# A change to a kernel

A Trainium2 kernel in raw Bass for eight cores. Each change is traced through the code before it is run; then its result is given, and at the end why.

## The inputs

From the reference program:

~~~python
kernel_name = 'mk_seq_preln_d1_jaxref_1024_16c090'
def setup_inputs(seed: int = 0):
    np.random.seed(seed)
    _w = jnp.asarray
    def _L0_attn_setup():
        import jax, jax.numpy as jnp
        import numpy as np
        HEADS = 16
        def fenwick_mask(T):
            m = np.zeros((T, T), dtype=bool)
            for i in range(T):
                j = i + 1
                while j <= T:
                    m[i, j - 1] = True
                    j += j & -j
                step = 1
                while i - step >= 0:
                    m[i, i - step] = True
                    step *= 2
            m &= np.tril(np.ones((T, T), dtype=bool))
            return jnp.asarray(m)
        key = jax.random.key(seed)
        ks = jax.random.split(key, 4)
        B, T, C = (2, 2048, 1024)
        x = jax.random.normal(ks[0], (B, T, C), dtype=jnp.float32)
        W_qkv = jax.random.normal(ks[1], (C, 3 * C), dtype=jnp.float32) * C ** (-0.5)
        b_qkv = jnp.zeros((3 * C,), dtype=jnp.float32)
        W_proj = jax.random.normal(ks[2], (C, C), dtype=jnp.float32) * C ** (-0.5)
        b_proj = jnp.zeros((C,), dtype=jnp.float32)
        return {'x': x, 'W_qkv': W_qkv, 'b_qkv': b_qkv, 'W_proj': W_proj, 'b_proj': b_proj}
    _L0_attn_in = _L0_attn_setup()
    def _L0_ffn_setup():
        import jax, jax.numpy as jnp
        import numpy as np
        D_MODEL = 1024
        M = 64
        INNER = 16
        key = jax.random.key(seed)
        ks = jax.random.split(key, 9)
        def init(k, shape, fan_in):
            bound = 1.0 / np.sqrt(fan_in)
            return jax.random.uniform(k, shape, jnp.float32, -bound, bound)
        x = jax.random.normal(ks[0], (16, 4096, D_MODEL), dtype=jnp.float32)
        Win = init(ks[1], (D_MODEL, M), D_MODEL)
        bin_ = init(ks[2], (M,), D_MODEL)
        W1 = init(ks[3], (M, INNER), 1)
        b1 = init(ks[4], (M, INNER), 1)
        W2 = init(ks[5], (M, INNER), INNER)
        b2 = init(ks[6], (M,), INNER)
        Wout = init(ks[7], (M, D_MODEL), M)
        bout = init(ks[8], (D_MODEL,), M)
        return {'x': x, 'Win': Win, 'bin_': bin_, 'W1': W1, 'b1': b1, 'W2': W2, 'b2': b2, 'Wout': Wout, 'bout': bout}
    _L0_ffn_in = _L0_ffn_setup()
    _d = {
        "L0_attn_x": _L0_attn_in["x"],
        "L0_attn_W_qkv": _L0_attn_in["W_qkv"],
        "L0_attn_b_qkv": _L0_attn_in["b_qkv"],
        "L0_attn_W_proj": _L0_attn_in["W_proj"],
        "L0_attn_b_proj": _L0_attn_in["b_proj"],
        "L0_ffn_Win": _L0_ffn_in["Win"],
        "L0_ffn_bin_": _L0_ffn_in["bin_"],
        "L0_ffn_W1": _L0_ffn_in["W1"],
        "L0_ffn_b1": _L0_ffn_in["b1"],
        "L0_ffn_W2": _L0_ffn_in["W2"],
        "L0_ffn_b2": _L0_ffn_in["b2"],
        "L0_ffn_Wout": _L0_ffn_in["Wout"],
        "L0_ffn_bout": _L0_ffn_in["bout"],
    }
    _x0 = _d["L0_attn_x"]
    _d["L0_attn_x"] = jax.random.normal(jax.random.fold_in(jax.random.key(seed), 1), (16, 2048, 1024), dtype=_x0.dtype)
    del _x0
    return _d
~~~

## The kernel

This version passes the check below. Parts that the changes do not touch are left out, as marked.

~~~python
import contextlib
import numpy as np
import concourse.bass as bass
import concourse.mybir as mybir
from concourse.bass_utils import run_bass_kernel_spmd
F32 = mybir.dt.float32
BF16 = mybir.dt.bfloat16
AF = mybir.ActivationFunctionType
OP = mybir.AluOpType
T, CH, BPC, NCORE = 2048, 256, 2, 8
C, H = 1024, 16
TPC = CH // 128
NCH = T // CH
NDC = C // 128
NIDX = BPC * NCH
NTL = NIDX * TPC
SLOT = 66
VA_W = H * SLOT
HPB = 6
RING = 5
XR = 4
FAR = (1024, 512, 256)
FAR0 = HPB * SLOT
NEG, KEEP = 0.0, 3.0e38
WARM = 32
# ... lines 26 to 38 left out
def qg_of(t):
    return t % (NCH * TPC)
def far_of(t):
    return [o for o in FAR if qg_of(t) * 128 >= o]
FARS = [sum(len(far_of(u)) for u in range(t)) for t in range(NTL + 1)]
FART = [sum(len(far_of(u)) > 0 for u in range(t)) for t in range(NTL + 1)]
FARD = [sum(len(far_of(u)) > 1 for u in range(min(t, NTL - 3))) for t in range(NTL + 1)]
FARV = [sum(len(far_of(u)) + (len(far_of(u)) == 3) for u in range(t)) for t in range(NTL + 1)]
# ... lines 47 to 64 left out
JOBS = pool_jobs()
JOBNO = {j: k for k, j in enumerate(JOBS)}
def build_program():
    nc = bass.Bass("TRN2", target_bir_lowering=False)
    def din(name, shape):
        return nc.dram_tensor(name, shape, F32, kind="ExternalInput").ap()
# ... lines 71 to 80 left out
    d_y = nc.dram_tensor("y", [BPC, T, C], F32, kind="ExternalOutput").ap()
    st = contextlib.ExitStack()
    def sbt(n, w, dt, p=128):
        return st.enter_context(nc.sbuf_tensor(n, [p, w], dt))
    def sem(n):
        return st.enter_context(nc.semaphore("m_" + n))
    def view(t, off, *dims):
        return bass.AP(t, off, [[t.shape[1], 128], *[list(d) for d in dims]])
    with st:
# ... lines 90 to 128 left out
        po = st.enter_context(nc.psum_tensor("p_o", [128, 3 * 512], F32))
        psc = [st.enter_context(nc.psum_tensor(f"p_sc{k}", [128, 512], F32)) for k in range(2)]
        pool3 = [st.enter_context(nc.psum_tensor(f"p_job{k}", [128, 512], F32)) for k in range(3)]
# ... lines 132 to 140 left out
        m_x1, m_q, m_k, m_v = sem("x1"), sem("q"), sem("k"), sem("v")
        m_sc, m_pv, m_fs, m_fa = sem("scores"), sem("pv"), sem("far_scores"), sem("far_added")
        m_pj, m_bp = sem("proj"), sem("bproj_mm")
        m_wi, m_w2, m_wo = sem("win"), sem("w2"), sem("wout")
        m_lv1, m_rs1, m_lv2, m_rs2 = sem("ln1_log"), sem("ln1_rstd"), sem("ln2_log"), sem("ln2_rstd")
        m_x1e, m_qe, m_ve = sem("xT_copied"), sem("q_copied"), sem("v_copied")
        m_exp, m_fx = sem("exp"), sem("far_exp")
        m_wie, m_h, m_w2e = sem("s_copied"), sem("hidden"), sem("g_copied")
        m_const, m_w2x, m_bvt, m_bpd = sem("const"), sem("w2_expanded"), sem("bv_columns"), sem("bproj_summed")
        m_bs1, m_mv1, m_n1 = sem("ln1_bn"), sem("ln1_mv"), sem("ln1_norm")
        m_bs2, m_mv2, m_n2 = sem("ln2_bn"), sem("ln2_mv"), sem("ln2_norm")
        m_ke, m_pad, m_e = sem("k_copied"), sem("q_padded"), sem("far_qk")
        m_qz = [sem(f"q_padded_in{i}") for i in range(TPC)]
        m_fd = sem("far_sets_added")
        m_mask, m_rc, m_on = sem("masked"), sem("o_recip"), sem("o_norm")
        m_r1, m_r2 = sem("resid1"), sem("resid2")
        m_ltr, m_lta, m_ltd, m_hd = sem("last_tr"), sem("last_act"), sem("last_dve"), sem("hidden_dve")
        m_xb, m_fv = sem("x_bias"), sem("far_values")
        nc.const_aps.register(F32, -8.0, cst[:, 0:1])
        nc.const_aps.register(F32, 1e-5, cst[:, 1:2])
        nc.const_aps.register(F32, 0.0, cst[:, 2:3])
        def x_tile(c, i):
            o = ((c % XR) * TPC + i) * C
            return xbuf[:, o:o + C]
        def x_half(t, g):
            o = ((t // TPC % XR) * TPC + t % TPC) * C + g * 512
            return xbuf[:, o:o + 512]
        def vslot(t):
            return (t % (RING * TPC)) * VA_W
        def far_set(t, j, w0, w):
            if t < NTL - 3 or t % 2 == 0:
                return tmp[:, j * VA_W + w0:j * VA_W + w0 + w]
            return (bpb[:, :].bitcast(BF16), xn1, xT)[j][:, w0:w0 + w]
        def kcol(dc, t):
            return dc * RING * CH + (t % (RING * TPC)) * 128
        def copied(job):
            k, c, j = job
            if k in ("Q", "K"):
                return (m_qe if k == "Q" else m_ke), 8 * c + 2 * j + 2
            if k == "PJ":
                return m_r1, 4 * c + j + 1
            if k == "BP":
                return m_bpd, j + 1
            s, per = {"X1": (m_x1e, 2), "V": (m_ve, 4), "WI": (m_wie, 1),
                      "W2": (m_w2e, 1), "WO": (m_r2, 4)}[k]
            return s, per * c + j + 1
        def bank_of(k, c, j):
            return pool3[JOBNO[(k, c, j)] % 3]
# ... lines 189 to 191 left out
            def dram(d, c, i):
                r = (c % NCH) * CH + i * 128
                return d[c // NCH, r:r + 128, :]
            def load_x(c, i):
                if c >= XR:
                    sp.wait_ge(m_dy[c % XR][i], 16 * (c // XR))
                sp.dma_start(x_tile(c, i), dram(d_x, c, i)).then_inc(m_dx[c % XR][i], 16)
            def store_y(c, i):
                sp.wait_ge(m_r2, 4 * c + 2 * i + 2)
                sp.dma_start(dram(d_y, c, i), x_tile(c, i)).then_inc(m_dy[c % XR][i], 16)
# ... lines 202 to 213 left out
            def x1_t(c, i):
                sp.wait_ge(m_n1, 2 * c + i + 1)
                if i == 0:
                    sp.wait_ge(m_v, 4 * (c - 1))
                sp.dma_start_transpose(view(xT, (c % 2) * NDC * CH + i * 128, (CH, NDC), (1, 128)),
                                       xn1[:, i * C:(i + 1) * C]).then_inc(m_x1t[i], 16)
            def x2_t(c, i):
                sp.wait_ge(m_n2, 2 * c + i + 1)
                if c:
                    sp.wait_ge(m_wi, c)
                else:
                    sp.wait_ge(m_bp, 2)
                sp.dma_start_transpose(view(xT2, i * 128, (CH, NDC), (1, 128)),
                                       xn2[:, i * C:(i + 1) * C]).then_inc(m_x2t[i], 16)
            def o_t(t):
                sp.wait_ge(m_on, t + 1)
                if t:
                    sp.wait_ge(m_pj, 2 * t)
                sp.dma_start_transpose(view(oT, 0, (128, NDC), (1, 128)), obuf[:, 0:C]).then_inc(m_ott, 16)
            def pad_q(c, i):
                z0 = i * NDC * 256
                sp.wait_ge(m_qe, 8 * c + 8)
                sp.wait_ge(m_sc, 8 * (TPC * (c - 1) + i + 1))
                for k in range(2):
                    p = slice(64 * k, 64 * k + 64)
                    dst = qZ[p, z0:z0 + NDC * 256].rearrange("p (d z q) -> p d z q", d=NDC, z=2)[:, :, k, :]
                    src = qT[p, :].rearrange("p (d i q) -> p d i q", d=NDC, i=TPC)[:, :, i, :]
                    sp.dma_start(dst, src).then_inc(m_qz[i], 16)
# ... lines 242 to 283 left out
        def _(pool):
            def by_dc(d, lo, hi):
                return d.rearrange("(n p) c -> p n c", p=128)[:, :, lo:hi]
            def into(t, wd, lo, hi):
                return t[:, :].rearrange("p (n c) -> p n c", c=wd)[:, :, lo:hi]
# ... lines 289 to 297 left out
            def add_bias(c, i):
                pool.wait_ge(m_n1, 2 * c + i + 1)
                for g in range(4):
                    xq = x_half(TPC * c + i, g // 2)[:, (g % 2) * 256:(g % 2) * 256 + 256]
                    pool.tensor_add(xq, xq, bpb[:, g * 256:(g + 1) * 256]).then_inc(m_xb)
            def far_values(t):
                offs = far_of(t)
                for j, o in enumerate(offs):
                    if j == 0:
# ... lines 307 to 317 left out
                    for g in range(4):
                        w0 = g * 4 * SLOT
                        pool.tensor_mul(far_set(t, j, w0, 4 * SLOT), vaug[:, v0 + w0:v0 + w0 + 4 * SLOT],
                                        view(sct, (t % TPC) * 48 + j * 16 + 4 * g, (1, 4), (0, SLOT))).then_inc(m_fv)
                if len(offs) == 3:
                    for g in range(4):
                        w0 = g * 4 * SLOT
                        if g == 0 and t < NTL - 3:
                            pool.wait_ge(m_fd, FARD[t + 1])
                        pool.wait_ge(m_fv, 4 * FARV[t] + 9 + g)
                        pool.tensor_add(far_set(t, 0, w0, 4 * SLOT), far_set(t, 0, w0, 4 * SLOT),
                                        far_set(t, 2, w0, 4 * SLOT)).then_inc(m_fv)
            pool.wait_ge(m_bpd, 2)
            for i in range(TPC):
# ... lines 332 to 342 left out
        def _(dve):
            def ln1_stats(c, i):
                dve.wait_ge(m_dx[c % XR][i], 16 * (c // XR + 1))
                for g in range(2):
                    dve.bn_stats(bs1[:, 12 * i + 6 * g:12 * i + 6 * g + 6],
                                 x_half(TPC * c + i, g)).then_inc(m_bs1)
                dve.wait_ge(m_bs1, 4 * c + 2 * i + 2)
                dve.bn_aggr(mv1[:, 2 * i:2 * i + 2], bs1[:, 12 * i:12 * i + 12]).then_inc(m_mv1)
            def ln1_norm(c, i):
                dve.wait_ge(m_rs1, c + 1)
                if c in (1, 2):
                    dve.wait_ge(m_x1, 2 * (c - 1) + i + 1)
                if c > 2:
                    dve.wait_ge(m_x1t[i], 16 * (c - 2))
                dve.tensor_scalar(xn1[:, i * C:(i + 1) * C], x_tile(c, i), mv1[:, 2 * i:2 * i + 1],
                                  rs1[:, i:i + 1], OP.subtract, OP.mult).then_inc(m_n1)
            def pad_first(i):
                z0 = i * NDC * 256
                dve.wait_ge(m_qe, 8)
                for k in range(2):
                    p = slice(64 * k, 64 * k + 64)
                    dst = qZ[p, z0:z0 + NDC * 256].rearrange("p (d z q) -> p d z q", d=NDC, z=2)[:, :, k, :]
                    src = qT[p, :].rearrange("p (d i q) -> p d i q", d=NDC, i=TPC)[:, :, i, :]
                    op = dve.tensor_copy(dst, src)
                op.then_inc(m_pad)
            def far_sum(t):
                if FARD[t + 1] == FARD[t]:
                    return
                dve.wait_ge(m_fv, 4 * FARV[t] + 8)
                dve.tensor_tensor(far_set(t, 0, 0, VA_W), far_set(t, 0, 0, VA_W), far_set(t, 1, 0, VA_W),
                                  OP.add).then_inc(m_fd)
            def far_qk(t, j):
                offs = far_of(t)
                if j >= len(offs):
                    return
                e, u = FARS[t] + j, t - offs[j] // 128
                dve.wait_ge(m_qe, 8 * (t // TPC) + 8)
                dve.wait_ge(m_ke, 8 * (u // TPC) + 8)
                if e >= 3:
                    dve.wait_ge(m_fs, e - 2)
                dve.tensor_mul(view(ebuf, (e % 3) * C, (128, NDC), (1, 128)),
                               view(qT, (t % TPC) * 128, (CH, NDC), (1, 128)),
                               view(kT, kcol(0, u), (RING * CH, NDC), (1, 128))).then_inc(m_e)
            def mask_p(s):
                w = 512 if qg_of(s // 8) else 256
                p0 = (s % 4) * 512
                dve.wait_ge(m_exp, s + 1)
                dve.tensor_tensor(pm[:, p0:p0 + w], pm[:, p0:p0 + w], mask[:, 0:w], OP.min).then_inc(m_mask)
            def o_norm(t):
                dve.wait_ge(m_pv, 8 * t + 8)
                if far_of(t):
                    dve.wait_ge(m_fa, FART[t + 1])
                dve.reciprocal(view(rec, 0, (6, 3), (1, 6)), view(po, 64, (512, 3), (SLOT, 6))).then_inc(m_rc)
                dve.wait_ge(m_rc, t + 1)
                if t:
                    dve.wait_ge(m_ott, 16 * t)
                dve.tensor_tensor(view(obuf, 0, (384, 3), (64, 6), (1, 64)),
                                  view(po, 0, (512, 3), (SLOT, 6), (1, 64)),
                                  view(rec, 0, (6, 3), (1, 6), (0, 64)), OP.mult).then_inc(m_on)
            def resid1(t, g):
                c, i = t // TPC, t % TPC
                if g == 0:
                    dve.wait_ge(m_xb, 4 * t + 4)
                dve.wait_ge(m_pj, 2 * t + g + 1)
                dve.tensor_tensor(x_half(t, g), bank_of("PJ", c, 2 * i + g)[:, :], x_half(t, g),
                                  OP.add).then_inc(m_r1)
                dve.wait_ge(m_r1, 2 * t + g + 1)
                dve.bn_stats(bs2[:, 12 * i + 6 * g:12 * i + 6 * g + 6], x_half(t, g)).then_inc(m_bs2)
                if g == 1:
                    dve.wait_ge(m_bs2, 2 * t + 2)
                    dve.bn_aggr(mv2[:, 2 * i:2 * i + 2], bs2[:, 12 * i:12 * i + 12]).then_inc(m_mv2)
            def ln2_norm(t):
                c, i = t // TPC, t % TPC
                dve.wait_ge(m_rs2, t + 1)
                if c:
                    dve.wait_ge(m_x2t[i], 16 * c)
                dve.tensor_scalar(xn2[:, i * C:(i + 1) * C], x_tile(c, i), mv2[:, 2 * i:2 * i + 1],
                                  rs2[:, i:i + 1], OP.subtract, OP.mult).then_inc(m_n2)
            def resid2(c, j):
                dve.wait_ge(m_wo, 4 * c + j + 1)
                h = x_half(TPC * c + j // 2, j % 2)
                dve.tensor_tensor(h, bank_of("WO", c, j)[:, :], h, OP.add).then_inc(m_r2)
            dve.memset(cst[:, 0:1], -8.0)
            dve.memset(cst[:, 1:2], 1e-5)
            dve.memset(cst[:, 2:3], 0.0).then_inc(m_const)
            for c in range(1):
                for i in range(TPC):
                    ln1_stats(c, i)
                for i in range(TPC):
                    ln1_norm(c, i)
            dve.memset(qZ[:, :], 0.0)
            dve.memset(view(vaug, 64, (SLOT, RING * TPC * H), (1, 1)), 1.0)
            dve.memset(view(vaug, 65, (SLOT, RING * TPC * H), (1, 1)), 0.0)
            dve.memset(view(po, 1024 + 4 * SLOT, (1, 2 * SLOT)), 1.0)
            dve.memset(bo[:, :], 0.0)
            dve.memset(gaug[64:65, :], 1.0).then_inc(m_const)
            dve.wait_ge(m_const, 2)
            dve.memset(bo[0:64, 0:1], 1.0)
            dve.memset(bo[64:128, 1:2], 1.0).then_inc(m_const)
            for i in range(TPC):
                ln1_stats(1, i)
            for i in range(TPC):
                ln1_norm(1, i)
            dve.wait_ge(m_col, 16)
            dve.tensor_copy(view(xT2, 0, (128, NDC), (1, 128)), view(col, BV, (1, NDC), (0, 128))).then_inc(m_bvt)
            pad_first(0)
            pad_first(1)
            dve.wait_ge(m_mk, 16)
            for n in range(NIDX - 1):
                nxt, ahead = n + 1 < NIDX, n + 2 < NIDX
                prev, prev2 = n >= 1, n >= 2
                for s in range(16):
                    if s == 2 and prev:
                        o_norm(TPC * n - 1)
                    if s == 10:
                        o_norm(TPC * n)
                    mask_p(16 * n + s)
                    if s == 0 and prev:
                        ln2_norm(TPC * (n - 1))
                    if s == 3 and n == 0:
                        dve.wait_ge(m_eye, 16)
                        for ic in range(8):
                            w2 = dve.tensor_scalar(w2exp[:, ic * 128:(ic + 1) * 128], eye[:, :],
                                                   col[:, W2C + ic:W2C + ic + 1], None, OP.mult)
                        w2.then_inc(m_w2x)
                    if s == 1 and prev2:
                        resid2(n - 2, 0)
                        resid2(n - 2, 1)
                    if s in (2, 3) and prev2:
                        resid2(n - 2, s)
                    if s == 4:
                        far_sum(TPC * n)
                    if s in (5, 6) and prev:
                        resid1(TPC * n - 1, s - 5)
                    if s == 8 and prev:
                        ln2_norm(TPC * n - 1)
                    if s == 8:
                        far_qk(TPC * (n + 1), 0)
                    if s == 9:
                        far_qk(TPC * (n + 1), 1)
                        far_qk(TPC * (n + 1), 2)
                    if n == 0 and s in (6, 7):
                        ln1_stats(2, s - 6)
                    if n and s in (7, 10) and ahead:
                        ln1_stats(n + 2, (7, 10).index(s))
                    if n == 0 and s in (9, 10):
                        ln1_norm(2, s - 9)
                    if s == 10 and n == 0:
                        dve.wait_ge(m_sm, 16)
                        for g in range(2):
                            dve.wait_ge(m_bp, g + 1)
                            dve.tensor_tensor(bpb[:, g * 512:(g + 1) * 512], bank_of("BP", 0, g)[:, :],
                                              bpb[:, g * 512:(g + 1) * 512], OP.add).then_inc(m_bpd)
                    if s in (11, 12):
                        far_qk(TPC * (n + 1) + 1, s - 11)
                    if n and s in (12, 13) and ahead:
                        ln1_norm(n + 2, s - 12)
                    if s in (13, 14):
                        resid1(TPC * n, s - 13)
                    if s == 14:
                        far_qk(TPC * (n + 1) + 1, 2)
                    if s == 15:
                        far_sum(TPC * n + 1)
            def last_copy(k, dst):
                dve.wait_ge(m_ltr, 2 * k + 2)
                dve.tensor_copy(dst, psc[1][:, :].bitcast(BF16)[:, 0:512].rearrange("p (d q) -> p d q", d=4)).then_inc(m_ltd)
            z, t = NIDX - 1, NTL - 1
            S = 16 * z
            ln2_norm(t - 3)
            resid2(z - 2, 0)
            mask_p(S)
            o_norm(t - 2)
            for s in (1, 2):
                mask_p(S + s)
            resid2(z - 2, 1)
            for s in (3, 4):
                mask_p(S + s)
            resid2(z - 2, 2)
            for s in (5, 6):
                mask_p(S + s)
            resid2(z - 2, 3)
            for s in (7, 8, 9):
                mask_p(S + s)
            o_norm(t - 1)
            for s in (10, 11):
                mask_p(S + s)
            resid1(t - 2, 0)
            for s in (12, 13):
                mask_p(S + s)
            resid1(t - 2, 1)
            for s in (14, 15):
                mask_p(S + s)
            ln2_norm(t - 2)
            o_norm(t)
            resid1(t - 1, 0)
            last_copy(0, view(qT, 512, (128, 4), (1, 128)))
            resid1(t - 1, 1)
            ln2_norm(t - 1)
            resid1(t, 0)
            resid1(t, 1)
            resid2(z - 1, 0)
            ln2_norm(t)
            resid2(z - 1, 1)
            last_copy(1, view(xT2, 4 * CH + 128, (CH, 4), (1, 128)))
            resid2(z - 1, 2)
            resid2(z - 1, 3)
            resid2(z, 0)
            resid2(z, 1)
            dve.wait_ge(m_wie, z + 2)
            for ic in range(4, 8):
                dve.tensor_scalar(hid[:, ic * CH + 128:ic * CH + 256], sdup[:, 128:256], col[:, W1 + ic:W1 + ic + 1],
                                  col[:, B1 + ic:B1 + ic + 1], OP.mult, OP.add).then_inc(m_hd)
            for ic in range(4, 8):
                h = hid[:, ic * CH + 128:ic * CH + 256]
                dve.wait_ge(m_hd, ic - 3)
                dve.tensor_scalar(h, h, 0.0, None, OP.max).then_inc(m_hd)
            resid2(z, 2)
            resid2(z, 3)
        @block.scalar
        def _(act):
            def ln1_rstd(c):
                act.wait_ge(m_mv1, 2 * c + 2)
                act.activation(lv1[:, :], view(mv1, 1, (2, TPC)), AF.Ln, bias=1e-5, scale=1.0).then_inc(m_lv1)
                act.wait_ge(m_lv1, c + 1)
                act.activation(rs1[:, :], lv1[:, :], AF.Exp, bias=0.0, scale=-0.5).then_inc(m_rs1)
            def ln2_rstd(t):
                i = t % TPC
                act.wait_ge(m_mv2, t + 1)
                act.activation(lv2[:, i:i + 1], mv2[:, 2 * i + 1:2 * i + 2], AF.Ln, bias=1e-5,
                               scale=1.0).then_inc(m_lv2)
                act.wait_ge(m_lv2, t + 1)
                act.activation(rs2[:, i:i + 1], lv2[:, i:i + 1], AF.Exp, bias=0.0, scale=-0.5).then_inc(m_rs2)
            def as_bf16(b):
                return b[:, :].bitcast(BF16).rearrange("p (d q) -> p d q", d=NDC)
            def x1_copy(c, i):
                act.wait_ge(m_x1, 2 * c + i + 1)
                act.activation(view(xT, (c % 2) * NDC * CH + i * 128, (CH, NDC), (1, 128)),
                               as_bf16(bank_of("X1", c, i)), AF.Copy).then_inc(m_x1e)
            def q_copy(c, j):
                act.wait_ge(m_q, 4 * c + j + 1)
                if j == 0 and c:
                    act.wait_ge(m_pad, TPC)
                    if c > 1:
                        for i in range(TPC):
                            act.wait_ge(m_qz[i], 32 * (c - 1))
                    if FARS[TPC * c]:
                        act.wait_ge(m_e, FARS[TPC * c])
                for k in range(2):
                    d = 2 * j + k
                    act.activation(qT[:, d * CH:(d + 1) * CH], bank_of("Q", c, j)[:, k * CH:(k + 1) * CH],
                                   AF.Identity, bias=col[:, BQ + d:BQ + d + 1], scale=1.0).then_inc(m_qe)
            def k_copy(c, j):
                act.wait_ge(m_k, 4 * c + j + 1)
                for k in range(2):
                    d = 2 * j + k
                    k0 = kcol(d, TPC * c)
                    act.activation(kT[:, k0:k0 + CH], bank_of("K", c, j)[:, k * CH:(k + 1) * CH], AF.Identity,
                                   bias=col[:, BK + d:BK + d + 1], scale=1.0).then_inc(m_ke)
            def v_copy(c, j):
                i, g = j // 2, j % 2
                t = TPC * c + i
                act.wait_ge(m_v, 4 * c + j + 1)
                if c and FARV[t - TPC]:
                    act.wait_ge(m_fv, 4 * FARV[t - TPC])
                if c and len(far_of(t - TPC)) == 3:
                    act.wait_ge(m_fv, 4 * FARV[t - TPC] + 4)
                act.activation(view(vaug, vslot(t) + g * 8 * SLOT, (SLOT, 8), (1, 64)),
                               view(bank_of("V", c, j), 0, (64, 8), (1, 64)), AF.Copy).then_inc(m_ve)
            def exp_p(s):
                w = 512 if qg_of(s // 8) else 256
                act.wait_ge(m_sc, s + 1)
                if s >= 4:
                    act.wait_ge(m_pv, s - 3)
                act.activation(pm[:, (s % 4) * 512:(s % 4) * 512 + w], psc[s % 2][:, 0:w], AF.Exp,
                               bias=-8.0, scale=0.125).then_inc(m_exp)
            def far_exp(t):
                if not far_of(t):
                    return
                i, w = t % TPC, 16 * len(far_of(t))
                act.wait_ge(m_fs, FARS[t + 1])
                if FARV[t - 1]:
                    act.wait_ge(m_fv, 4 * FARV[t - 1])
                act.activation(sct[:, i * 48:i * 48 + w], po[:, 1024 + FAR0 + i * 48:1024 + FAR0 + i * 48 + w],
                               AF.Exp, bias=-8.0, scale=0.125).then_inc(m_fx)
            def s_copy(c):
                act.wait_ge(m_wi, c + 1)
                act.activation(sdup[:, :], bank_of("WI", c, 0)[:, 0:CH], AF.Identity, bias=col[:, BIN:BIN + 1],
                               scale=1.0).then_inc(m_wie)
            def hidden(c, ic):
                if ic == 0:
                    act.wait_ge(m_wie, c + 1)
                    if c:
                        act.wait_ge(m_w2, c)
                act.activation(hid[:, ic * CH:(ic + 1) * CH], sdup[:, :], AF.Relu, bias=col[:, B1 + ic:B1 + ic + 1],
                               scale=col[:, W1 + ic:W1 + ic + 1]).then_inc(m_h)
            def g_copy(c):
                act.wait_ge(m_w2, c + 1)
                if c:
                    act.wait_ge(m_wo, 4 * c)
                act.activation(gaug[0:64, :], bank_of("W2", c, 0)[0:64, 0:CH], AF.Identity,
                               bias=col[0:64, B2:B2 + 1], scale=1.0).then_inc(m_w2e)
            act.wait_ge(m_const, 1)
            act.wait_ge(m_col, 16)
            ln1_rstd(0)
            for i in range(TPC):
                x1_copy(0, i)
            ln1_rstd(1)
            for j in range(3):
                q_copy(0, j)
            for i in range(TPC):
                x1_copy(1, i)
            q_copy(0, 3)
            for j in range(4):
                q_copy(1, j)
            for j in range(4):
                k_copy(0, j)
            k_copy(1, 0)
            act.wait_ge(m_const, 3)
            for n in range(NIDX - 1):
                nxt, ahead, prev = n + 1 < NIDX, n + 2 < NIDX, n >= 1
                for s in range(16):
                    exp_p(16 * n + s)
                    if n == 0 and s == 1:
                        k_copy(1, 1)
                    if n == 0 and s == 2:
                        v_copy(0, 0)
                        v_copy(0, 1)
                        k_copy(1, 2)
                    if n == 0 and s == 4:
                        k_copy(1, 3)
                    if n == 0 and s in (5, 6):
                        v_copy(0, s - 3)
                    if n == 0 and s in (7, 8, 9):
                        v_copy(1, s - 7)
                    if n == 0 and s == 8:
                        ln1_rstd(2)
                    if s in (0, 1) and nxt and n:
                        k_copy(n + 1, s)
                    if s in (2, 3) and nxt and n:
                        q_copy(n + 1, s - 2)
                    if s == 7 and prev:
                        ln2_rstd(TPC * n - 1)
                    if s in (4, 7) and nxt and n:
                        q_copy(n + 1, 2 + (s == 7))
                    if s in (8, 9) and nxt and n:
                        k_copy(n + 1, s - 6)
                    if s == 10 and nxt and n:
                        v_copy(n + 1, 0)
                    if s == 11 and nxt:
                        far_exp(TPC * (n + 1))
                        if ahead and n:
                            ln1_rstd(n + 2)
                        if n:
                            v_copy(n + 1, 1)
                    if s == 12:
                        if nxt and n:
                            v_copy(n + 1, 2)
                        if prev:
                            s_copy(n - 1)
                    if s in (13, 14) and prev:
                        for ic in range(4 * s - 52, 4 * s - 48):
                            hidden(n - 1, ic)
                    if s == 15:
                        ln2_rstd(TPC * n)
                        if prev:
                            g_copy(n - 1)
                        far_exp(TPC * (n + 1) + 1)
                        if nxt:
                            v_copy(n + 1, 3)
            def last_copy(k, dst):
                act.wait_ge(m_ltr, 2 * k + 1)
                act.activation(dst, psc[0][:, :].bitcast(BF16)[:, 0:512].rearrange("p (d q) -> p d q", d=4),
                               AF.Copy).then_inc(m_lta)
            def s_tile(c, i):
                act.wait_ge(m_wi, c + i + 1)
                act.activation(sdup[:, i * 128:(i + 1) * 128], bank_of("WI", c, i)[:, 0:128], AF.Identity,
                               bias=col[:, BIN:BIN + 1], scale=1.0).then_inc(m_wie)
            def hidden_tile(c, i, ic0, ic1):
                act.wait_ge(m_wie, c + i + 1)
                for ic in range(ic0, ic1):
                    act.activation(hid[:, ic * CH + i * 128:ic * CH + (i + 1) * 128], sdup[:, i * 128:(i + 1) * 128],
                                   AF.Relu, bias=col[:, B1 + ic:B1 + ic + 1],
                                   scale=col[:, W1 + ic:W1 + ic + 1]).then_inc(m_h)
            def g_tile(c, i):
                act.wait_ge(m_w2, c + i + 1)
                act.activation(gaug[0:64, i * 128:(i + 1) * 128], bank_of("W2", c, i)[0:64, 0:128], AF.Identity,
                               bias=col[0:64, B2:B2 + 1], scale=1.0).then_inc(m_w2e)
            z, t = NIDX - 1, NTL - 1
            for s in range(16):
                exp_p(16 * z + s)
            ln2_rstd(t - 2)
            s_copy(z - 1)
            last_copy(0, view(qT, 0, (128, 4), (1, 128)))
            hidden(z - 1, 0)
            hidden(z - 1, 1)
            ln2_rstd(t - 1)
            for ic in range(2, 8):
                hidden(z - 1, ic)
            g_copy(z - 1)
            ln2_rstd(t)
            s_tile(z, 0)
            act.wait_ge(m_w2, z)
            hidden_tile(z, 0, 0, 4)
            last_copy(1, view(xT2, 128, (CH, 4), (1, 128)))
            hidden_tile(z, 0, 4, 8)
            s_tile(z, 1)
            act.wait_ge(m_wo, 4 * z)
            g_tile(z, 0)
            hidden_tile(z, 1, 0, 4)
            g_tile(z, 1)
        @block.tensor
        def _(pe):
            taken = []
            def take(k, c, j):
                no = len(taken)
                assert JOBS[no] == (k, c, j), (JOBS[no], k, c, j)
                if no >= 3:
                    pe.wait_ge(*copied(JOBS[no - 3]))
                taken.append((k, c, j))
                return pool3[no % 3]
            def transposes(b, src, o):
                for d in range(NDC):
                    t = pe.transpose(b[:, :].bitcast(BF16)[:, d * 128:(d + 1) * 128],
                                     src[:, o + d * 128:o + (d + 1) * 128], ident[:, :])
                return t
            def x1(c, i):
                b = take("X1", c, i)
                pe.wait_ge(m_n1, 2 * c + i + 1)
                transposes(b, xn1, i * C).then_inc(m_x1)
            def qk(kind, m_done, w0, c, j):
                b = take(kind, c, j)
                if j == 0:
                    if c < 2:
                        pe.wait_ge(m_x1e, 2 * c + 2)
                    else:
                        pe.wait_ge(m_x1t[0], 16 * (c - 1))
                        pe.wait_ge(m_x1t[1], 16 * (c - 1))
                for k in range(2):
                    for d in range(NDC):
                        w = d * 3 * C + w0 + (2 * j + k) * 128
                        x0 = ((c % 2) * NDC + d) * CH
                        t = pe.matmul(b[:, k * CH:(k + 1) * CH], wqkv[:, w:w + 128], xT[:, x0:x0 + CH],
                                      start=(k == 0 and d == 0), stop=(k == 1 and d == NDC - 1))
                t.then_inc(m_done)
            def q(c, j):
                qk("Q", m_q, 0, c, j)
            def k(c, j):
                qk("K", m_k, C, c, j)
            def v(c, j):
                i, g = j // 2, j % 2
                b = take("V", c, j)
                for d in range(NDC):
                    x0 = ((c % 2) * NDC + d) * CH + i * 128
                    w = d * 3 * C + 2 * C + g * 512
                    t = pe.matmul(b[:, :], xT[:, x0:x0 + 128], wqkv[:, w:w + 512], start=(d == 0),
                                  stop=(d == NDC - 1))
                t.then_inc(m_v)
            def scores(s):
                t, hp = s // 8, s % 8
                if hp == 0:
                    if t < TPC:
                        pe.wait_ge(m_pad, t + 1)
                    else:
                        pe.wait_ge(m_qz[t % TPC], 32 * (t // TPC))
                    pe.wait_ge(m_ke, 8 * (t // TPC) + 8)
                if s >= 2:
                    pe.wait_ge(m_exp, s - 1)
# ... lines 810 to 816 left out
            def pv(s):
# ... lines 818 to 826 left out
                for hh in range(2):
                    h = 2 * hp + hh
                    o0 = (h // HPB) * 512 + (h % HPB) * SLOT
                    for d in range(nd):
                        p0 = (s % 4) * 512 + d * 256 + hh * 128
                        v0 = vslot(t - d) + h * SLOT
                        m = pe.matmul(po[:, o0:o0 + SLOT], pm[:, p0:p0 + 128], vaug[:, v0:v0 + SLOT],
                                      start=(h % HPB == 0 and d == 0),
                                      stop=(not far_of(t) and (h % HPB == HPB - 1 or h == H - 1)
                                            and d == nd - 1))
                m.then_inc(m_pv)
            def far_scores(t):
                offs = far_of(t)
                for j in range(len(offs)):
                    if j == 0:
                        pe.wait_ge(m_on, 2 * (t // TPC) - 1)
                        if FART[t]:
                            pe.wait_ge(m_fx, FART[t])
                    e = FARS[t] + j
                    pe.wait_ge(m_e, e + 1)
                    for d in range(NDC):
                        o0 = 1024 + FAR0 + (t % TPC) * 48 + j * 16 + 2 * d
                        e0 = (e % 3) * C + d * 128
                        m = pe.matmul(po[:, o0:o0 + 2], ebuf[:, e0:e0 + 128], bo[:, :], start=True, stop=True)
                    m.then_inc(m_fs)
            def far_add(t):
                n = min(2 if t >= NTL - 3 else 1, len(far_of(t)))
                if not n:
                    return
                pe.wait_ge(m_fv, 4 * FARV[t + 1])
                if FARD[t + 1]:
                    pe.wait_ge(m_fd, FARD[t + 1])
# ... lines 859 to 864 left out
            def proj(t, g):
                b = take("PJ", t // TPC, 2 * (t % TPC) + g)
                if g == 0:
                    pe.wait_ge(m_ott, 16 * (t + 1))
                for d in range(NDC):
                    m = pe.matmul(b[:, :], oT[:, d * 128:(d + 1) * 128],
                                  wproj[:, d * C + g * 512:d * C + (g + 1) * 512], start=(d == 0),
                                  stop=(d == NDC - 1))
                m.then_inc(m_pj)
            def bproj(g):
                b = take("BP", 0, g)
                for d in range(NDC):
                    m = pe.matmul(b[:, :], xT2[:, d * 128:(d + 1) * 128],
                                  wproj[:, d * C + g * 512:d * C + (g + 1) * 512], start=(d == 0),
                                  stop=(d == NDC - 1))
                m.then_inc(m_bp)
            def w_in(c):
                b = take("WI", c, 0)
                pe.wait_ge(m_x2t[0], 16 * (c + 1))
                pe.wait_ge(m_x2t[1], 16 * (c + 1))
                for d in range(NDC):
                    m = pe.matmul(b[:, 0:CH], win[:, d * 128:(d + 1) * 128], xT2[:, d * CH:(d + 1) * CH],
                                  start=(d == 0), stop=(d == NDC - 1))
                m.then_inc(m_wi)
            def w_2(c):
                b = take("W2", c, 0)
                for ic in range(8):
                    pe.wait_ge(m_h, 8 * c + ic + 1)
                    m = pe.matmul(b[:, 0:CH], w2exp[:, ic * 128:(ic + 1) * 128], hid[:, ic * CH:(ic + 1) * CH],
                                  start=(ic == 0), stop=(ic == 7))
                m.then_inc(m_w2)
            def w_out(c, j):
                i, g = j // 2, j % 2
                b = take("WO", c, j)
                if j == 0:
                    pe.wait_ge(m_w2e, c + 1)
                pe.matmul(b[:, :], gaug[:, i * 128:(i + 1) * 128], wout[:, g * 512:(g + 1) * 512], start=True,
                          stop=True).then_inc(m_wo)
            pe.wait_ge(m_id, 16)
            for i in range(TPC):
                x1(0, i)
            pe.wait_ge(m_x1e, 2)
            for _ in range(WARM):
                pe.matmul(psc[1][:, :], ident[:, :], xT[:, 0:512], start=True, stop=True)
            pe.wait_ge(m_wq, 16)
            for j in range(3):
                q(0, j)
            for i in range(TPC):
                x1(1, i)
            q(0, 3)
            for j in range(4):
                q(1, j)
            pe.wait_ge(m_wk, 16)
            for j in range(4):
                k(0, j)
            k(1, 0)
            pe.wait_ge(m_const, 3)
            for n in range(NIDX - 1):
                nxt, prev, prev2 = n + 1 < NIDX, n >= 1, n >= 2
                for s in range(16):
                    S = 16 * n + s
                    scores(S)
                    if s not in (2, 10) and S >= 2:
                        pv(S - 2)
                    if s == 0:
                        if nxt and n:
                            k(n + 1, 0)
                        if prev2:
                            w_out(n - 2, 0)
                            w_out(n - 2, 1)
                    if s == 1:
                        if prev:
                            far_add(TPC * n - 1)
                        if nxt and n:
                            k(n + 1, 1)
                    if s in (2, 3):
                        if nxt and n:
                            q(n + 1, s - 2)
                        if prev2:
                            w_out(n - 2, s)
                    if n == 0 and s == 1:
                        k(1, 1)
                    if n == 0 and s == 2:
                        pe.wait_ge(m_wv, 16)
                        v(0, 0)
                        v(0, 1)
                        k(1, 2)
                    if n == 0 and s == 4:
                        k(1, 3)
                    if n == 0 and s in (5, 6):
                        v(0, s - 3)
                    if n == 0 and s in (7, 8, 9):
                        v(1, s - 7)
                    if s == 2:
                        pv(S - 2)
                    if s in (5, 6) and prev:
                        proj(TPC * n - 1, s - 5)
                    if s == 9:
                        far_add(TPC * n)
                    if s in (4, 7) and nxt and n:
                        q(n + 1, 2 + (s == 7))
                    if s in (8, 9) and nxt and n:
                        k(n + 1, s - 6)
                    if s == 10:
                        if n == 0:
                            pe.wait_ge(m_wp, 16)
                            pe.wait_ge(m_bvt, 1)
                            bproj(0)
                            bproj(1)
                        if nxt and n:
                            v(n + 1, 0)
                        pv(S - 2)
                    if s == 11:
                        if nxt:
                            far_scores(TPC * (n + 1))
                            if n:
                                v(n + 1, 1)
                    if s == 12:
                        if nxt and n:
                            v(n + 1, 2)
                        if prev:
                            if n == 1:
                                pe.wait_ge(m_wf, 16)
                            w_in(n - 1)
                    if s in (13, 14):
                        proj(TPC * n, s - 13)
                    if s == 15:
                        if prev:
                            if n == 1:
                                pe.wait_ge(m_w2x, 1)
                                pe.wait_ge(m_wu, 16)
                            w_2(n - 1)
                        far_scores(TPC * (n + 1) + 1)
                        if nxt:
                            v(n + 1, 3)
            def last_transposes(k, src, o):
                for h in range(2):
                    for d in range(4):
                        t = pe.transpose(psc[h][:, :].bitcast(BF16)[:, d * 128:(d + 1) * 128],
                                         src[:, o + (4 * h + d) * 128:o + (4 * h + d + 1) * 128], ident[:, :])
                    t.then_inc(m_ltr)
            def w_in_tile(c, i):
                b = take("WI", c, i)
                for d in range(NDC):
                    m = pe.matmul(b[:, 0:128], win[:, d * 128:(d + 1) * 128],
                                  xT2[:, d * CH + i * 128:d * CH + (i + 1) * 128], start=(d == 0),
                                  stop=(d == NDC - 1))
                m.then_inc(m_wi)
            def w_2_part(b, i, ic):
                h0 = ic * CH + i * 128
                return pe.matmul(b[:, 0:128], w2exp[:, ic * 128:(ic + 1) * 128], hid[:, h0:h0 + 128],
                                 start=(ic == 0), stop=(ic == 7))
            def w_out_half(c, j):
                i, g = j // 2, j % 2
                b = take("WO", c, j)
                pe.matmul(b[:, :], gaug[:, i * 128:(i + 1) * 128], wout[:, g * 512:(g + 1) * 512], start=True,
                          stop=True).then_inc(m_wo)
            def last_proj(g):
                b = take("PJ", z, 2 + g)
                for d in range(NDC):
                    if g == 0 and d == 0:
                        pe.wait_ge(m_lta, 1)
                    if g == 0 and d == 4:
                        pe.wait_ge(m_ltd, 1)
                    m = pe.matmul(b[:, :], qT[:, d * 128:(d + 1) * 128],
                                  wproj[:, d * C + g * 512:d * C + (g + 1) * 512], start=(d == 0),
                                  stop=(d == NDC - 1))
                m.then_inc(m_pj)
            def w_2_tile(c, i):
                b = take("W2", c, i)
                for ic in range(8):
                    if i == 0 or ic < 4:
                        pe.wait_ge(m_h, 8 * (c + i) + ic + 1)
                    else:
                        pe.wait_ge(m_hd, ic + 1)
                    m = w_2_part(b, i, ic)
                m.then_inc(m_w2)
            z, t = NIDX - 1, NTL - 1
            S = 16 * z
            scores(S)
            pv(S - 2)
            w_out(z - 2, 0)
            w_out(z - 2, 1)
            scores(S + 1)
            pv(S - 1)
            far_add(t - 2)
            scores(S + 2)
            w_out(z - 2, 2)
            scores(S + 3)
            for s in range(4):
                pv(S + s)
                scores(S + s + 4)
            w_out(z - 2, 3)
            pv(S + 4)
            scores(S + 8)
            pv(S + 5)
            scores(S + 9)
            pv(S + 6)
            pv(S + 7)
            scores(S + 10)
            far_add(t - 1)
            scores(S + 11)
            proj(t - 2, 0)
            scores(S + 12)
            pv(S + 8)
            pv(S + 9)
            scores(S + 13)
            proj(t - 2, 1)
            pv(S + 10)
            pv(S + 11)
            scores(S + 14)
            pv(S + 12)
            scores(S + 15)
            for s in range(13, 16):
                pv(S + s)
            far_add(t)
            proj(t - 1, 0)
            proj(t - 1, 1)
            w_in(z - 1)
            pe.wait_ge(m_exp, 8 * NTL)
            pe.wait_ge(m_on, t + 1)
            last_transposes(0, obuf, 0)
            last_proj(0)
            last_proj(1)
            w_2(z - 1)
            w_out(z - 1, 0)
            w_out(z - 1, 1)
            pe.wait_ge(m_x2t[0], 16 * (z + 1))
            w_in_tile(z, 0)
            pe.wait_ge(m_n2, t + 1)
            pe.wait_ge(m_lta, 1)
            pe.wait_ge(m_ltd, 1)
            last_transposes(1, xn2, C)
# ... lines 1098 to 1111 left out
def host_layout(inputs):
    def f32(name):
        return np.ascontiguousarray(inputs[name], dtype=np.float32)
    def cols(a):
        return a.reshape(-1, 128).T
    b_qkv = f32("L0_attn_b_qkv")
    W1, b1, W2 = f32("L0_ffn_W1"), f32("L0_ffn_b1"), f32("L0_ffn_W2")
    def pairs(a):
        return np.concatenate([a[:, 0::2], a[:, 1::2]], axis=0)
    bin2 = np.tile(f32("L0_ffn_bin_"), 2)[:, None]
    b22 = np.tile(f32("L0_ffn_b2"), 2)[:, None]
# ... lines 1123 to 1127 left out
    return {
# ... lines 1129 to 1136 left out
        "eye64x4": np.ascontiguousarray(np.tile(np.eye(64, dtype=np.float32), (2, 2))),
    }
def kernel(**inputs):
    nc = build_program()
    x = np.ascontiguousarray(inputs["L0_attn_x"], dtype=np.float32)
    base = host_layout(inputs)
    in_maps = []
    for core in range(NCORE):
        m = dict(base)
        m["x"] = np.ascontiguousarray(x[core * BPC:(core + 1) * BPC])
        in_maps.append(m)
    res = run_bass_kernel_spmd(nc, in_maps, core_ids=list(range(NCORE)))
    out = np.concatenate([r["y"] for r in res.results], axis=0)
    return np.ascontiguousarray(out.astype(np.float32))
~~~

## The check

Each version is built for the chip and then run in the instruction-level simulator with its race detector on. The run must end, and the outputs must be finite and agree with the reference within bounds. A version can fail by a data race, a semaphore race, a deadlock, NaN or inf, wrong values, a read of memory that it has not written, or a refusal by the build. The simulator fills memory that was never written with NaN and refuses most reads of bytes that still belong to an earlier tile.

## Change 1, to the kernel above

~~~diff
--- before.py
+++ after.py
@@ -493,14 +493,15 @@
                             dve.wait_ge(m_bp, g + 1)
                             dve.tensor_tensor(bpb[:, g * 512:(g + 1) * 512], bank_of("BP", 0, g)[:, :],
                                               bpb[:, g * 512:(g + 1) * 512], OP.add).then_inc(m_bpd)
-                    if s in (11, 12):
-                        far_qk(TPC * (n + 1) + 1, s - 11)
+                    if s == 11:
+                        far_qk(TPC * (n + 1) + 1, 0)
+                    if s == 12:
+                        far_qk(TPC * (n + 1) + 1, 1)
+                        far_qk(TPC * (n + 1) + 1, 2)
                     if n and s in (12, 13) and ahead:
                         ln1_norm(n + 2, s - 12)
                     if s in (13, 14):
                         resid1(TPC * n, s - 13)
-                    if s == 14:
-                        far_qk(TPC * (n + 1) + 1, 2)
                     if s == 15:
                         far_sum(TPC * n + 1)
             def last_copy(k, dst):
@@ -699,6 +700,8 @@
                             v_copy(n + 1, 2)
                         if prev:
                             s_copy(n - 1)
+                    if s == 14:
+                        far_exp(TPC * (n + 1) + 1)
                     if s in (13, 14) and prev:
                         for ic in range(4 * s - 52, 4 * s - 48):
                             hidden(n - 1, ic)
@@ -706,7 +709,6 @@
                         ln2_rstd(TPC * n)
                         if prev:
                             g_copy(n - 1)
-                        far_exp(TPC * (n + 1) + 1)
                         if nxt:
                             v_copy(n + 1, 3)
             def last_copy(k, dst):
@@ -986,6 +988,8 @@
                             if n == 1:
                                 pe.wait_ge(m_wf, 16)
                             w_in(n - 1)
+                    if s == 14:
+                        far_scores(TPC * (n + 1) + 1)
                     if s in (13, 14):
                         proj(TPC * n, s - 13)
                     if s == 15:
@@ -994,7 +998,6 @@
                                 pe.wait_ge(m_w2x, 1)
                                 pe.wait_ge(m_wu, 16)
                             w_2(n - 1)
-                        far_scores(TPC * (n + 1) + 1)
                         if nxt:
                             v(n + 1, 3)
             def last_transposes(k, src, o):
~~~

### Trace

1. Hunks in order.
 - DVE: `far_qk(TPC * (n + 1) + 1, 2)` moves from s == 14 to s == 12, after j = 1. It touches ebuf, qT, kT, m_qe, m_ke, m_fs and m_e.
 - ACT: `far_exp(TPC * (n + 1) + 1)` moves from s == 15 (after `exp_p`, `ln2_rstd` and `g_copy`) to s == 14, ahead of `hidden`. It touches sct, p_o bank 2, m_fs, m_fv and m_fx.
 - PE: `far_scores(TPC * (n + 1) + 1)` moves from s == 15 (after `w_2`) to s == 14, ahead of `proj(TPC * n, 1)`. It touches ebuf, bo, p_o, m_on, m_fx, m_e and m_fs.

2. DVE hunk: is the ebuf slot free at s = 12? For t = 2n+3 and j = 2, the line `dve.wait_ge(m_fs, e - 2)` asks for FARS[t] when t has three offsets. With n = 4, t = 11: FARS[11] counts 1+1 for u = 2, 3, then 2·4 for u = 4..7, then 3·3 for u = 8..10, which is 19. Entry e = 21 waits for m_fs >= 19. That is the end of `far_scores(10)`, issued on PE at s == 11. That call needs m_on >= 9, from `o_norm(8)` on DVE at s == 10, and m_e from `far_qk(10, ...)` at s = 8 and 9. All of these precede s = 12, so the wait can be met and the slot is protected.

3. PE hunk: can `far_scores(11)` run at s = 14? It waits for m_on >= 9 (met at s = 10), m_fx >= FART[11] (`far_exp(10)`, ACT s == 11), and m_e up to 22, which DVE reaches at its s = 12. Before it, `proj(8, 0)` at s = 13 takes a bank that needs V(5, 1) copied, done on ACT at s == 11. Job order is unchanged, because `far_scores` takes no pool bank. The body of `scores` is partly left out, but its printed exp wait for S = 78 is m_exp >= 77, from `exp_p(76)` at s = 12. Nothing here waits on a later step.

4. ACT hunk: what does `far_exp(11)` wait for at n = 4, s = 14? First m_fs >= FARS[12] = 22, supplied by step 3. Then `act.wait_ge(m_fv, 4 * FARV[t - 1])` with t - 1 = 10. FARV[10] is 1+1 for u = 2, 3, plus 2·4 for u = 4..7, plus (3+1)·2 for u = 8, 9, giving 18. The wait is m_fv >= 72, so it covers the four adds that end `far_values(9)`.

5. Who supplies those adds? On the pool, `far_values(9)` has three offsets and 9 < 29, so at g == 0 it runs `pool.wait_ge(m_fd, FARD[t + 1])`. FARD[10] counts u = 4..9, which is 6. Without these adds m_fv can reach only 4·17 = 68. The sixth m_fd increment is `far_sum(9)`. With TPC·n + 1 = 9, DVE issues it at n = 4 under `if s == 15`. `far_sum(8)` at s == 4 gives only the fifth. Lines of `far_values` are left out, but these printed waits stand whatever those lines hold.

6. Can DVE reach `far_sum(9)` while ACT is still at s = 14? At s = 15 DVE first runs `mask_p(79)`, whose line is `dve.wait_ge(m_exp, s + 1)`, so m_exp >= 80. The eightieth increment comes from `exp_p(79)`, the first ACT call of s = 15. ACT has not passed the `far_exp(11)` wait of s = 14, so m_exp stands at 79.
 The cycle: ACT `far_exp(11)` waits for m_fv 72; the pool's add waits for m_fd 6; DVE `far_sum(9)` stands behind `mask_p(79)`; that waits for `exp_p(79)`, queued behind `far_exp(11)`. The Trainium skill (PSUM page) states that ScalarE and VectorE queues are strict FIFO, so neither engine can step around its wait.

7. Did the old order have this cycle? `exp_p(79)` preceded `far_exp(11)` on ACT, so `mask_p(79)` and `far_sum(9)` could run and the adds followed. The even-tile call at s == 11, `far_exp(10)`, waits for FARV[9] = 14, hence `far_sum(8)` at s = 4, which is safely earlier.

8. Do earlier trips get through? At n = 0, FARV[2] is 0 and the wait is skipped. For n = 1..3 the last tile covered is 3, 5 or 7, each with fewer than three offsets, so no add and no m_fd wait enters the m_fv count; the printed lines make no cycle there. The `hidden` calls now behind `far_exp` feed `w_2` at PE s = 15, after `far_scores`, so they add no further loop.

9. Forecast: the ebuf and p_o accesses keep their waits, and no race appears ahead of the stall. The wait cycle at n = 4 depends on no timing: ACT, the pool and DVE hold one another, and PE and the stores follow. The expected failure is a hang.

Verdict before the run: it deadlocks (chance of passing: 2 in 100).

### Result

The version deadlocked.

~~~text
DeadlockException: Deadlock detected!
simulate(): machine quiescent with 5 timeline(s) still parked — deadlock:
  Core 0: DVE waits for ACT, ACT waits for PL, PL waits for DVE.
  Core 0: DVE is stuck at I-1794 (EventSemaphore, just before kernel.py:390): m_exp (Sem152) is 79 and must be >= 80. ACT I-3704 (Activation, kernel.py:617) would add 1, but comes 8 instructions after I-3696, where ACT is stuck; 176 more instructions would add to it.
  Core 0: ACT is stuck at I-3696 (EventSemaphore, just before kernel.py:626): m_far_values (Sem183) is 68 and must be >= 72. PL I-717 (TensorTensor, kernel.py:328) would add 1, but comes 2 instructions after I-715, where PL is stuck; 267 more instructions would add to it.
  Core 0: PL is stuck at I-715 (EventSemaphore, just before kernel.py:328): m_far_sets_added (Sem172) is 5 and must be >= 6. DVE I-1797 (TensorTensor, kernel.py:372) would add 1, but comes 3 instructions after I-1794, where DVE is stuck; 15 more instructions would add to it.
  Core 0: SP is stuck at I-197 (EventSemaphore, just before kernel.py:226): m_ln2_norm (Sem166) is 8 and must be >= 9. DVE I-1802 (TensorScalarPtr, kernel.py:419) would add 1, but comes 8 instructions after I-1794, where DVE is stuck; 23 more instructions would add to it.
  Core 0: PE is stuck at I-7386 (EventSemaphore, just before kernel.py:895): m_hidden (Sem155) is 28 and must be >= 29. ACT I-3698 (Activation, kernel.py:637) would add 1, but comes 2 instructions after I-3696, where ACT is stuck; 103 more instructions would add to it.
~~~

## Trying a fix

Steps 4 to 6 hold: ACT's `m_far_values` 68 of 72, the pool's `m_far_sets_added` 5 of 6 and DVE's `m_exp` 79 of 80 are that cycle. The repair issues `far_sum(TPC * n + 1)` before the mask of s == 15, keeping the early `far_exp`.

~~~diff
--- before.py
+++ after.py
@@ -503,5 +503,5 @@
                     if s in (13, 14):
                         resid1(TPC * n, s - 13)
-                    if s == 15:
+                    if s == 14:
                         far_sum(TPC * n + 1)
             def last_copy(k, dst):
~~~

At the stall `m_far_values` is 68 and `far_sum(9)` needs only 64, so after `resid1(8, 1)` it can run and release the pool, then ACT. Its own wait still guards the in-place add, and the order of `m_fd` increments is unchanged. The risk is tile 29 at n = 14: its sets lie in reused buffers whose waits are left out, and one might need work behind the early `far_exp(31)`. That seems less likely than not. Chance of passing: 86 in 100.

The patched version passed the check.

The pass confirms that the early `far_exp` and `far_scores` can stay once `far_sum(TPC * n + 1)` precedes the mask of s == 15, and that the forecast's fear for tile 29, a guess at left-out waits, did not come true. The patched version was not run on a chip. It cures the fault and takes back nothing of the change. Its price in order is that `mask_p(16 * n + 15)` now stands behind the `m_fv` wait of `far_sum`.

## Why change 1 failed

The deciding rule is that an engine stopped at a wait cannot supply any increment queued behind it. It rests on the code's waits and on the strict FIFO queues of ScalarE, VectorE and GpSimdE, from the Trainium skill's PSUM page: a chip would hang too. Before the change, the mask's exp stood ahead of `far_exp` on ACT, so the mask, `far_sum` and the pool's adds could all finish.

The trace in hindsight. Steps 5 and 6 decided it, and both hold: the adds need `far_sum(9)`, and that stands behind `mask_p(79)`. Step 3 rested partly on the left-out body of `scores`; the message settles that point, since PE had gone past `far_scores(11)` to the `m_hidden` wait of `w_2(3)`, its fifth. Step 5 rested on printed waits although `far_values` is partly left out, and the pool is stuck at that `m_fd` wait. The race checks of steps 2 and 9 were not tested beyond the stall by the failing run; the patched version ran to the end with the detector on and showed no race.

To carry over. When a wait-bearing call moves ahead of another increment on the same in-order engine, follow its count back through every engine that supplies it, and check that none needs the increment now queued behind the moved call. Do this at the first trip where the supplier gains an extra stage, here the first odd tile with three offsets.
